# A change to a kernel

A Trainium2 kernel in raw Bass. Each change is traced through the code before it is run; then its result is given, and at the end why.

## The inputs

From the reference program:

~~~python
kernel_name = 'mk_gps_d4_gnn_r16_3df359'
~~~

The reference program's inputs, by name, type and shape:

~~~text
x: float32 [512, 768]
src: int32 [16384]
dst: int32 [16384]
L0_gnn_W1: float32 [768, 6144]
L0_gnn_a_src1: float32 [8, 768]
L0_gnn_a_dst1: float32 [8, 768]
L0_gnn_b1: float32 [6144]
L0_gnn_W2: float32 [6144, 768]
L0_gnn_a_src2: float32 [1, 768]
L0_gnn_a_dst2: float32 [1, 768]
L0_gnn_b2: float32 [768]
L0_mix_ln1_g: float32 [768]
L0_mix_ln1_b: float32 [768]
L0_mix_qkv_w: float32 [768, 2304]
L0_mix_qkv_b: float32 [2304]
L0_mix_w_orf: float32 [12, 64, 384]
L0_mix_proj_w: float32 [768, 768]
L0_mix_proj_b: float32 [768]
L0_mix_ln2_g: float32 [768]
L0_mix_ln2_b: float32 [768]
L0_mix_fc1_w: float32 [768, 3072]
L0_mix_fc1_b: float32 [3072]
L0_mix_fc2_w: float32 [3072, 768]
L0_mix_fc2_b: float32 [768]
L0_ffn_input_ids: int32 [1, 128]
L0_ffn_gate_w: float32 [768, 8]
L0_ffn_gate_bias: float32 [8]
L0_ffn_w1: float32 [8, 768, 192]
L0_ffn_w2: float32 [8, 192, 768]
L0_ffn_w3: float32 [8, 768, 192]
L0_ffn_w1s: float32 [768, 192]
L0_ffn_w2s: float32 [192, 768]
L0_ffn_w3s: float32 [768, 192]
L1_gnn_W1: float32 [768, 768]
L1_gnn_a_src1: float32 [8, 96]
L1_gnn_a_dst1: float32 [8, 96]
L1_gnn_b1: float32 [768]
L1_gnn_W2: float32 [768, 768]
L1_gnn_a_src2: float32 [1, 768]
L1_gnn_a_dst2: float32 [1, 768]
L1_gnn_b2: float32 [768]
L1_mix_ln_gamma: float32 [768]
L1_mix_ln_beta: float32 [768]
L1_mix_w_qkv: float32 [2304, 768]
L1_mix_w_proj: float32 [768, 768]
L1_mix_b_proj: float32 [768]
L1_ffn_fc1_w: float32 [192, 768]
L1_ffn_fc1_b: float32 [192]
L1_ffn_fc2_w: float32 [768, 192]
L1_ffn_fc2_b: float32 [768]
L1_ffn_gate_pair: float32 [6, 2, 768]
L1_ffn_atom_in_w: float32 [5, 192, 768]
L1_ffn_atom_in_b: float32 [5, 192]
L1_ffn_atom_out_w: float32 [5, 768, 192]
L1_ffn_atom_out_b: float32 [5, 768]
L1_ffn_balance_bias: float32 [6, 2]
L2_gnn_W: float32 [768, 768]
L2_gnn_b: float32 [768]
L2_mix_Wq: float32 [768, 768]
L2_mix_bq: float32 [768]
L2_mix_Wk: float32 [768, 768]
L2_mix_bk: float32 [768]
L2_mix_Wv: float32 [768, 768]
L2_mix_bv: float32 [768]
L2_mix_Wo: float32 [768, 768]
L2_mix_bo: float32 [768]
L2_ffn_shared_gate: float32 [768, 1536]
L2_ffn_shared_up: float32 [768, 1536]
L2_ffn_shared_down: float32 [1536, 768]
L2_ffn_routed_gate: float32 [3, 768, 1536]
L2_ffn_routed_up: float32 [3, 768, 1536]
L2_ffn_routed_down: float32 [3, 1536, 768]
L2_ffn_router_w: float32 [768, 3]
L2_ffn_routing_bias: float32 [3]
L3_gnn_W: float32 [768, 768]
L3_gnn_b: float32 [768]
L3_mix_qkv_w: float32 [768, 2304]
L3_mix_qkv_b: float32 [2304]
L3_mix_proj_w: float32 [768, 768]
L3_mix_proj_b: float32 [768]
L3_mix_fc1_w: float32 [768, 3072]
L3_mix_fc1_b: float32 [3072]
L3_mix_fc2_w: float32 [3072, 768]
L3_mix_fc2_b: float32 [768]
L3_mix_ln1_w: float32 [768]
L3_mix_ln1_b: float32 [768]
L3_mix_ln2_w: float32 [768]
L3_mix_ln2_b: float32 [768]
L3_ffn_router_w: float32 [768, 8]
L3_ffn_w1: float32 [8, 768, 192]
L3_ffn_b1: float32 [8, 192]
L3_ffn_w2: float32 [8, 192, 768]
L3_ffn_b2: float32 [8, 768]
~~~

## The kernel

This version passes the check below. Parts that the changes do not touch are left out, as marked.

~~~python
from contextlib import ExitStack, contextmanager
import concourse.bass as bass
import numpy as np
from concourse import mybir
F32 = mybir.dt.float32
F32R = mybir.dt.float32r
BF16 = mybir.dt.bfloat16
I32 = mybir.dt.int32
I16 = mybir.dt.int16
ALU = mybir.AluOpType
ACT = mybir.ActivationFunctionType
AX_X = mybir.AxisListType.X
P = 128
N = 512
D = 768
KC = D // P
NT = N // P
# ... lines 18 to 22 left out
GAT = 8
# ... lines 24 to 49 left out
class Side:
# ... lines 51 to 63 left out
    def loop(self, what, n):
        key = f"{what}/{self.name}"
        self.per = self.events.get(key, {})
        before, held = dict(self.seen), dict(self.pending)
# ... lines 68 to 107 left out
    "mlp3/act": {"tile_for_act": 6, "act_own": 6},
# ... lines 109 to 120 left out
def build(nc, t, out, only=None, LOOP_EVENTS={}):
# ... lines 122 to 130 left out
    with ctx:
# ... lines 132 to 141 left out
        aux = sb("aux", [P, 4, N])
        with ExitStack() as s:
            A, B, H = ((sb(f"{n}_hi", [P, KC, N], F32R, s), sb(f"{n}_lo", [P, KC, N], F32R, s)) for n in "ABH")
        exp_02, head_f, exp_1 = ((sb(f"{n}_0", [P, KC, N]), sb(f"{n}_1", [P, KC, N])) for n in ("exp_02", "head_f", "exp_1"))
# ... lines 146 to 152 left out
        row = sb("row", [P, N])
# ... lines 154 to 162 left out
        ident = sb("ident", [P, P])
        ones = sb("ones", [P, P])
        ones_r = sb("ones_r", [P, P], F32R)
        ones_b = sb("ones_b", [P, 2], BF16)
        nv = sb("nv", [P, 16, NT])
        al = sb("al", [P, 2, NT, GAT])
        gat_v = sb("gat_v", [P, 4, NT, GAT])
# ... lines 170 to 174 left out
        with ExitStack() as s:
            edge_w = [sb(f"edge_w{u}", [P, NT, N], F32, s) for u in range(2)]
# ... lines 177 to 211 left out
        ps = ctx.enter_context(nc.psum_tensor("ps", [P, 8, N], F32))
        scr_n = scr[:, :, :].rearrange("p k n -> p (k n)").rearrange("p (m d) -> p m d", m=NT)
        hidden = exp_1[0]
        counts_f = exp_02[0]
        spread = w1_ring[:, :, :].rearrange("p a d -> p (a d)")[:, 0:NT * N].rearrange("p (m n) -> p m n", m=NT)
# ... lines 217 to 223 stand in the diff
        def w1_slot(n):
            return w1_ring[:, n] if n < 4 else w1_last[:, :]
        W1_RING, W1_EARLY = 5, 4
# ... lines 227 to 244 left out
        w_high, w_split, w_used = sem("w_high"), sem("w_split"), sem("w_used")
# ... lines 246 to 258 left out
        logits_out, row_terms, row_sets = sem("logits_out"), sem("row_terms"), sem("row_sets")
        exps_merged, inv_made = sem("exps_merged"), sem("inv_made")
# ... lines 261 to 263 left out
        def _(sp):
# ... lines 265 to 270 left out
            for n, (first, count, whole, before) in enumerate(stretches):
# ... lines 272 to 275 left out
                freed, freed_turns = raw_used if whole else w_split, before + count
                with sp.Fori(1, count) as i:
                    for b in range(6):
                        sp.wait_ge(freed, i * 6 + (before * 6 + b - 5))
                        load(i + first, b)
        @block.gpsimd
        def _(pool):
            pool.memset(ident[:, :], 0.0).then_inc(pool_done, 1)
            pool.wait_ge(pool_done, 1)
            pool.affine_select(out=ident[:, :], in_=ident[:, :], compare_op=ALU.not_equal, fill=1.0, base=0,
# ... lines 286 to 289 left out
            pool.memset(ones_b[:, :], 1.0).then_inc(setup_done, 1)
            pool.memset(nv[:, :, :], 0.0).then_inc(setup_done, 1)
            def split(turn, n, b):
                pool.wait_ge(raw_in[b], turn * 16 + 16)
                if n > 0:
                    pool.wait_ge(w_used, n * 6 + (b - 5))
# ... lines 296 to 307 left out
        def _(pe):
            S = Side(pe, "pe", None, LOOP_EVENTS)
            S.pending = {}
            def use(b):
                if S.pending.get(b):
                    reader = S.pending.pop(b)
                    pe.wait_ge(bank_free[reader][b], S.due(bank_free[reader][b]))
            def done(mm, b, reader):
                mm.then_inc(tile_for[reader], 1)
                S.pending[b] = reader
            def blocks(n=1):
                pe.wait_ge(w_split, S.due(w_split, n))
            owed = [0]
            def blocks_used(n=1, last=True):
                if not last:
                    owed[0] += n
                    return
                pe.matmul(ps[0:2, 7, 0:2], ones_b[:, :], ones_b[:, :], start=True, stop=True,
                          skip_group_check=True).then_inc(w_used, n)
# ... lines 327 to 329 left out
            def whole_block_used(last=False):
                raw_owed[0] += 1
                if last:
                    raw_given_back(pe.matmul(ps[0:2, 7, 0:2], ones_b[:, :], ones_b[:, :], start=True, stop=True,
                                             skip_group_check=True))
# ... lines 335 to 340 left out
            def mm3(o, wh, wl, xh, xl, first, last):
                mm = pe.matmul(o, wh, xh, start=first, stop=False, skip_group_check=True)
                if owed[0]:
                    mm.then_inc(w_used, owed[0])
# ... lines 345 to 347 left out
            def tile_t(b, g, j, X, reader, chunks=range(KC), c0=0, c1=N, since=None, mid=None):
                use(b)
                for n, k in enumerate(chunks):
                    if since:
                        pe.wait_ge(dve_to_pe, since[k])
# ... lines 353 to 359 left out
            def turn_t(X, reader, since=None, last=True, staged=False, after=None, behind_chunk=None, halfway=None):
                if since:
                    blocks(3)
                    if staged:
                        pe.wait_ge(dve_to_pe, since[2])
                    for j in range(3):
                        use(j)
                    for k in range(KC):
                        pe.wait_ge(dve_to_pe, since[k])
                        for j in range(3):
                            mm = mm3(ps[:, j], w_hi[:, 0, j, k], w_lo[:, 0, j, k], X[0][:, k], X[1][:, k], k == 0, k == KC - 1)
                            if k == KC - 1:
                                done(mm, j, reader)
                        if behind_chunk:
                            behind_chunk(k)
                    blocks_used(3, False)
                    if after:
                        after(2)
                for g in range(1 if since else 0, 2):
                    for j in range(3):
                        blocks()
                        tile_t(3 * g + j, g, j, X, reader, mid=(lambda: halfway(3 * g + j)) if halfway else None)
                        blocks_used(1, last and g == 1 and j == 2)
                        if after:
                            after(3 * g + j)
            def turn_n(X, reader, mid=None, since=None, last=True):
                if since:
# ... lines 387 to 389 left out
                    for k in range(KC):
                        pe.wait_ge(dve_to_pe, since[k])
# ... lines 392 to 424 left out
            def norm(since=None):
                use(6)
                for j in range(KC):
                    if since:
                        pe.wait_ge(dve_to_pe, since[j])
                    elif j in S.pending:
                        pe.wait_ge(bank_free["dve"][j], S.seen.get(bank_free["dve"][j].name, 0) + 1)
                    mm = pe.matmul(ps[:, 6], ones[:, :], norm_src[0][:, j], start=j == 0, stop=j == KC - 1,
                                   skip_group_check=True)
                done(mm, 6, "dve")
                use(7)
                for j in range(KC):
                    pe.wait_ge(act_to_pe, S.due(act_to_pe))
                    mm = pe.matmul(ps[:, 7], ones[:, :], aux[:, j % 4], start=j == 0, stop=j == KC - 1,
                                   skip_group_check=True)
# ... lines 440 to 477 left out
            def gat_den():
                use(6)
                for m in range(NT):
                    pe.wait_ge(dve_to_pe, S.due(dve_to_pe))
                    pe.matmul(ps[:, 6], ones_r[:, :], e_hi[:, m], start=m == 0, stop=False, skip_group_check=True)
                    mm = pe.matmul(ps[:, 6], ones_r[:, :], e_lo[:, m], start=False, stop=m == NT - 1,
                                   skip_group_check=True)
# ... lines 485 to 501 left out
            def x_to_nodes(units):
                for u in units:
                    half, w = divmod(u, KC)
# ... lines 505 to 510 left out
            def head_den():
                use(7)
                for m in range(NT):
                    pe.wait_ge(e_split, S.due(e_split))
                    pe.matmul(ps[:, 7], ones_r[:, :], e_hi[:, m], start=m == 0, stop=False, skip_group_check=True)
                    mm = pe.matmul(ps[:, 7], ones_r[:, :], e_lo[:, m], start=False, stop=m == NT - 1,
                                   skip_group_check=True)
# ... lines 518 to 576 left out
            def linear_attention(X, what):
                with S.loop(what, 3) as i:
# ... lines 579 to 597 left out
                    for g in range(2):
                        pe.wait_ge(dve_to_pe, S.due(dve_to_pe))
                        use(6 + g)
                        for m in range(NT):
                            mm = pe.matmul(ps[:, 6 + g, 0:P + 2], k_n[:, g, m], v_n[:, g, m], start=m == 0, stop=m == NT - 1,
                                           skip_group_check=True)
# ... lines 604 to 613 left out
            def performer(X):
# ... lines 615 to 647 left out
                def keys_values(c, h):
                    use(6)
                    for r in range(3):
                        for m in range(NT):
                            mm = pe.matmul(ps[:, 6, r * 68:r * 68 + 66], k_feat[:, m, r * P:r * P + P],
                                           v_at(c // 3, m)[:, 2 * (c % 3) + h], start=m == 0, stop=m == NT - 1,
                                           skip_group_check=True)
# ... lines 655 to 701 left out
            def combine_rows():
                pe.wait_ge(dve_to_pe, S.due(dve_to_pe))
                use(6)
                for m in range(NT):
                    mm = pe.transpose(ps[0:16, 6, m * P:m * P + P], comb_n[:, m], ident[:, :])
                done(mm, 6, "dve")
            def experts(X, what, n, per_chunk):
                def expert(first):
                    turn_t(X, "act", normed, last=False)
                    if first:
                        combine_rows()
                    pe.wait_ge(dve_to_pe, S.due(dve_to_pe))
                    if not per_chunk:
                        use(6)
                        done(pe.matmul(ps[:, 6], sel_now[:, 0:P], comb_t[:, :], start=True, stop=True), 6, "dve")
                    for g in range(2):
                        for j in range(3):
                            blocks()
                            f = 3 * g + j
                            tile_t(f, g, j, X, "dve")
                            if per_chunk:
                                use(6)
                                done(pe.matmul(ps[:, 6], sel_now[:, f * P:f * P + P], comb_t[:, :], start=True, stop=True),
                                     6, "dve")
                            blocks_used(1, False)
                    turn_t(H, "dve", chunks_due())
                expert(True)
                with S.loop(what, n - 1):
                    expert(False)
            def transposes(src, reader, dst_tile_free=True):
                for j in range(KC):
                    use(j)
                    for m in range(NT):
                        mm = pe.transpose(ps[:, j, m * P:m * P + P], src(m, j), ident[:, :])
                    done(mm, j, reader)
            def degrees():
                pe.wait_ge(dve_to_pe, S.due(dve_to_pe))
                use(0)
                for m in range(NT):
                    mm = pe.matmul(ps[:, 0], ones[:, :], counts_f[:, m], start=m == 0, stop=m == NT - 1, skip_group_check=True)
                done(mm, 0, "dve")
            def to_nodes(src):
                for g in range(2):
                    for m in range(NT):
                        b = (4 * g + m) % 6
                        use(b)
                        for c in range(3):
                            mm = pe.transpose(ps[:, b, c * P:c * P + P], src[:, 3 * g + c, m * P:m * P + P], ident[:, :])
# ... lines 750 to 752 left out
            for e in range(EC):
                pe.wait_ge(hot_made, e + 1)
                for m in range(NT):
                    mm = pe.matmul(ps[:, m], hot[:, e % 4, 0, m * P:m * P + P], hot[:, e % 4, 1, :], start=e == 0,
                                   stop=e == EC - 1, skip_group_check=True)
# ... lines 758 to 762 left out
            for m in range(NT):
                use(4 + m % 2)
                for k in range(NT):
                    mm = pe.transpose(ps[:, 4 + m % 2, k * P:k * P + P], aux[:, k, m * P:m * P + P], ident[:, :])
# ... lines 767 to 770 left out
            def gat_logits():
                pe.wait_ge(u_split, S.due(u_split))
                use(6)
                for k in range(KC):
                    pe.wait_ge(dve_to_pe, plain[k])
# ... lines 776 to 788 stand in the diff
                pe.wait_ge(row_terms, half + 1)
# ... lines 790 to 806 stand in the diff
                    for m in range(NT):
                        t = 4 * g + m
                        b = (0, 1, 4, 5)[t % 4]
                        use(b)
                        c = slice(m * P, m * P + P)
# ... lines 812 to 820 stand in the diff
                for k in range(NT):
                    pe.wait_ge(dve_to_pe, S.due(dve_to_pe))
                for m in range(NT):
                    for k in range(NT):
                        mm = pe.matmul(ps[:, b, m * P:m * P + C2], e_one[h % 4](k)[:, m * P:m * P + P],
                                       head_n[k // 2][:, k % 2, h], start=k == 0, stop=k == NT - 1, skip_group_check=True)
# ... lines 827 to 830 left out
            def norm_of(src, since=None):
                norm_src[0] = src
                norm(since)
            ran = lambda p: p in parts
            if part("mix0"):
                turn_t(H, "dve", performer(B))
                norm_of(acc)
                for i in range(3):
                    turn_t(B, "act", None if i else normed, last=False)
                    for j in range(KC):
                        S.pending.pop(j)
                    turn_t(H, "dve", chunks_due(), staged=True)
                turn_t(B, "act", last=False, after=lambda f: attention_terms() if f == 3 else
# ... lines 844 to 846 left out
                turn_t(H, "dve", chunks_due(), last=False, staged=True,
                       after=lambda f: x_to_nodes(range(4 * f - 12, 4 * f - 8)) if f >= 3 else None,
                       behind_chunk=lambda k: head_rows() if k == 0 else None)
# ... lines 850 to 854 left out
                for h in range(GAT):
# ... lines 856 to 861 left out
                    if h + 1 < GAT:
                        turn_n(H, "dve", last=False)
# ... lines 864 to 869 left out
            if part("ffn0"):
                norm_of(x)
                router_t(A, R0, 8)
                experts(A, "experts0", 2, True)
                for j in range(2):
                    blocks()
                    tile_t(j, 0, j, A, "act")
                    blocks_used(1, False)
                pe.wait_ge(dve_to_pe, S.due(dve_to_pe))
                for j in range(2):
# ... lines 880 to 883 left out
                    blocks_used(1, False)
                blocks(2)
                for f in range(KC):
                    use(f)
                    for c in range(2):
# ... lines 889 to 891 left out
                        mm = mm3(ps[:, f], w[0], w[1], H[0][:, c], H[1][:, c], c == 0, c == 1)
                    done(mm, f, "dve")
                blocks_used(2)
            norm_src[0] = x
            plain = norm_twice()
# ... lines 897 to 920 stand in the diff
                    if h + 4 < GAT:
                        gat_head_rows(h + 4)
                unpend()
# ... lines 924 to 926 left out
                turn_n(H, "act", since=chunks_due())
# ... lines 928 to 931 left out
            if part("ffn1"):
# ... lines 933 to 935 left out
                for k in range(KC):
                    mm = pe.matmul(ps[:, 6, 0:30], ones[:, :], aux[:, k % 4, (k // 4) * 32:(k // 4) * 32 + 30],
                                   start=k == 0, stop=k == KC - 1, skip_group_check=True)
                done(mm, 6, "dve")
                turn = first_turn("ffn1")
                for n in range(2):
                    for f in range(KC):
# ... lines 943 to 946 left out
                        for k in range(KC):
                            if q == 0:
                                pe.wait_ge(dve_to_pe, normed[k])
                            mm = pe.matmul(ps[:, f, c], raw[:, f // 3, f % 3, k], acc[:, k, c], start=k == 0,
                                           stop=k == KC - 1, skip_group_check=True)
# ... lines 952 to 957 left out
                for n in range(2):
                    for f in range(KC):
                        whole_block(turn + 2 + n, f)
                        if n == 0:
                            use(f)
                            for k in range(2):
                                if f == 0:
                                    pe.wait_ge(act_to_pe, S.due(act_to_pe))
                                mm = pe.matmul(ps[:, f], raw[:, f // 3, f % 3, k], scr[:, k], start=k == 0, stop=k == 1,
                                               skip_group_check=True)
# ... lines 968 to 973 left out
                        for k in range(2, KC) if n == 0 else range(KC):
                            mm = pe.matmul(o, raw[:, f // 3, f % 3, k], scr[:, 3, (6 * n + k) * 8 - 16:(6 * n + k) * 8 - 8],
                                           start=k == (2 if n == 0 else 0), stop=k == KC - 1, skip_group_check=True)
# ... lines 977 to 979 left out
                for f in range(KC):
                    mm = pe.matmul(ps[:, 6, 96 + f * 8:104 + f * 8], atom_b[:, f * P:f * P + P], cls_w[:, :], start=True,
                                   stop=True, skip_group_check=True)
# ... lines 983 to 985 left out
            if part("gnn2"):
                turn_n(A, "act", since=normed)
                graph_t("dve", True)
            if part("mix2"):
                turn_t(H, "dve", linear_attention(A, "attention2"))
# ... lines 991 to 1004 left out
            if part("ffn3"):
# ... lines 1006 to 1041 left out
                for n in range(3):
                    if n == 0:
                        pe.wait_ge(act_to_pe, S.due(act_to_pe))
                    for f in range(KC):
                        whole_block(turn + 3 + n, f)
                        use(f)
                        for e in range(3 * n, min(3 * n + 3, 8)):
                            for h in range(2):
                                k, q = 2 * (e - 3 * n) + h, 2 * e + h
                                mm = pe.matmul(ps[:, f, e * 64:e * 64 + 64], raw[:, f // 3, f % 3, k],
                                               hidden[:, q // 8, q % 8 * 64:q % 8 * 64 + 64], start=h == 0, stop=h == 1,
                                               skip_group_check=True)
# ... lines 1054 to 1068 left out
        def _(act):
# ... lines 1070 to 1072 left out
            def freed(ins, b):
                ins.then_inc(bank_free["act"][b], 1)
                act.wait_ge(bank_free["act"][b], S.due(bank_free["act"][b]))
# ... lines 1076 to 1091 left out
            def norm(src, dst, X, beta=None):
# ... lines 1093 to 1098 left out
                act.activation(row[:, :], row[:, :], ACT.Sqrt).then_inc(act_to_dve, 1)
                if X:
                    for j in range(KC):
                        act.wait_ge(dve_to_act, S.due(dve_to_act))
                        bias = {"bias": col(beta, j)} if beta else {}
                        act.activation(X[0][:, j], dst[:, j], ACT.Identity, **bias).then_inc(act_to_dve, 1)
            def norm_twice(beta):
# ... lines 1106 to 1113 left out
                act.activation(row[:, :], row[:, :], ACT.Sqrt).then_inc(act_to_dve, 1)
                for j in range(KC):
                    act.wait_ge(dve_to_act, S.due(dve_to_act))
                    act.activation(B[0][:, j], acc[:, j], ACT.Identity, bias=col(beta, j)).then_inc(act_to_dve, 1)
# ... lines 1118 to 1130 left out
            def edge_weights():
                act.wait_ge(tile_for["act"], S.due(tile_for["act"], 2))
                for m in range(NT):
# ... lines 1134 to 1137 left out
                    e2 = act.activation(aux[:, q + 1], ps[:, 3], ACT.Exp, bias=nv[:, 3, m:m + 1])
                    if m < NT - 1:
                        e2.then_inc(act_to_dve, 1)
                    else:
                        freed(e2, 3)
# ... lines 1143 to 1145 left out
            def head_output(bias, from_psum=False):
                for s in range(KC + 1):
                    if s < KC:
# ... lines 1149 to 1155 left out
                        act.activation(aux[:, q], src, ACT.Exp, bias=bias(s))
                        r = act.activation(aux[:, q + 1], src, ACT.Relu, bias=bias(s))
# ... lines 1158 to 1162 left out
                    if s >= 1:
                        act.wait_ge(dve_to_act, S.due(dve_to_act))
                        act.activation(H[0][:, s - 1], scr[:, s - 1], ACT.Identity, bias=-1.0).then_inc(act_to_dve, 1)
# ... lines 1166 to 1189 left out
            def gelu_turn(i, slots=True):
                for j in range(KC):
# ... lines 1192 to 1195 left out
                    S.step(act.activation(ps[:, j], ps[:, j], ACT.Gelu_apprx_tanh, bias=col("L0_mix_fc1_b", i * KC + j)))
                    act.copy(H[0][:, j], ps[:, j]).then_inc(act_to_dve, 1)
# ... lines 1198 to 1202 left out
            def gat_feature(u):
                g, m = divmod(u, NT)
                b = (0, 1, 4, 5)[u % 4]
                act.wait_ge(tile_for["act"], S.due(tile_for["act"]))
                freed(act.copy(head_n[m // 2][:, m % 2, 4 * g:4 * g + 4, 0:C1],
# ... lines 1208 to 1219 stand in the diff
                freed(e2, b + 1)
                act.wait_ge(bank_free["act"][b], S.due(bank_free["act"][b]))
                mark(act_to_dve)
            def gat_scaled(h):
                accn = acc[:, :, :].rearrange("p k n -> p (k n)").rearrange("p (m d) -> p m d", m=NT)
                act.wait_ge(inv_made, h + 1)
                for m in range(NT):
                    ins = act.activation(accn[:, m, h * C1:h * C1 + C1], ps[:, h % 2, m * P:m * P + C1], ACT.Identity,
                                         scale=gat_inv[:, h % 2, m:m + 1])
                freed(ins, h % 2)
# ... lines 1230 to 1232 left out
            def head_weights(h):
                act.wait_ge(tile_for["act"], S.due(tile_for["act"], 2))
                for m in range(NT):
                    q = 2 * (m % 2)
                    e1 = act.activation(aux[:, q], ps[:, 6], ACT.Exp, bias=al[:, 0, m, h:h + 1])
                    if m == NT - 1:
                        freed(e1, 6)
                    e2 = act.activation(aux[:, q + 1], ps[:, 7], ACT.Exp, bias=nv[:, 3, m:m + 1])
                    if m < NT - 1:
                        e2.then_inc(exps_made, 1)
                    else:
                        freed(e2, 7)
# ... lines 1245 to 1251 left out
            def head_elu(h):
                for s in range(KC + 1):
                    if s < KC:
                        b = col("L0_gnn_b1", h * KC + s)
                        act.wait_ge(tile_for["act"], S.due(tile_for["act"]))
                        S.step(act.activation(elu_exp[:, s], ps[:, s], ACT.Exp, bias=b))
                        act.activation(ps[:, s], ps[:, s], ACT.Relu, bias=b).then_inc(act_to_dve, 1)
                    if s >= 1:
                        act.wait_ge(dve_to_act, S.due(dve_to_act))
                        act.activation(H[0][:, s - 1], ps[:, s - 1], ACT.Identity, bias=-1.0).then_inc(act_to_dve, 1)
            def x_nodes():
                for u in range(2 * KC):
                    half, w = divmod(u, KC)
                    o = x_n[:, :, :].rearrange("p m d -> p (m d)") if half == 0 else A[0][:, :, :].rearrange("p k n -> p (k n)")
# ... lines 1266 to 1268 left out
            def performer():
# ... lines 1270 to 1278 left out
                for s in range(-1, 2 * KC):
                    c, h = divmod(s, 2)
                    for m in range(NT if s >= 0 else 0):
                        act.wait_ge(tile_for["act"], S.due(tile_for["act"]))
                        freed(act.activation(k_feat[:, m], ps[:, 3 + bank, 0:ORF], ACT.Exp), 3 + bank)
# ... lines 1284 to 1317 left out
            def gelu_mlp(what, bias, func):
                with S.loop(what, 4) as i:
                    for j in range(KC):
                        act.wait_ge(tile_for["act"], S.due(tile_for["act"]))
                        S.step(act.activation(ps[:, j], ps[:, j], func, bias=col(bias, i * KC + j)))
                        act.copy(H[0][:, j], ps[:, j]).then_inc(act_to_dve, 1)
            def experts(what, n):
                with S.loop(what, n) as i:
                    gated_high(KC)
            def gated_high(chunks):
# ... lines 1328 to 1330 left out
                for j in range(chunks):
                    high(H[0][:, j], scr[:, j])
            def router_exp():
                act.wait_ge(dve_to_act, S.due(dve_to_act))
                act.activation(gate_s[:, 1], gate_s[:, 0], ACT.Exp).then_inc(act_to_dve, 1)
# ... lines 1336 to 1345 left out
            act.copy(ident_r[:, :], ident[:, :])
# ... lines 1347 to 1373 left out
            if "ffn0" in parts:
# ... lines 1375 to 1379 left out
                act.activation(gate_s[:, 2], gate_s[:, 1], ACT.Exp, scale=-1.0).then_inc(act_to_dve, 1)
# ... lines 1381 to 1389 left out
                experts("experts0", 2)
                act.wait_ge(w1_free, GAT_W1 + 1 + KC)
                act.copy(u_hi[:, :, :], u_all[:, :, :]).then_inc(u_high, 1)
                gated_high(2)
            norm_twice("L1_mix_ln_beta")
            if "mix1" in parts:
# ... lines 1396 to 1410 stand in the diff
                load_rows(ROW_L1B)
                act.wait_ge(dve_to_act, S.due(dve_to_act))
                features_n()
                edge_weights()
            if "ffn1" in parts:
# ... lines 1416 to 1421 left out
                act.activation(rt[:, 3, 0:6], rt[:, 2, 0:6], ACT.Exp).then_inc(act_to_dve, 1)
                for q in range(12):
                    act.wait_ge(tile_for["act"], S.due(tile_for["act"]))
                    b = col("L1_ffn_in_b", q)
                    if q < 2:
                        freed(act.activation(scr[:, q], ps[:, q], ACT.Gelu, bias=b), q)
                        mark(act_to_pe)
                    else:
                        freed(act.activation(scr[:, 2, q * 8 - 16:q * 8 - 8], ps[:, q % 6, 0:8], ACT.Gelu, bias=b), q % 6)
                mark(act_to_dve)
                act.wait_ge(dve_to_act, S.due(dve_to_act))
                act.activation(row[:, :], row[:, :], ACT.Sqrt).then_inc(act_to_dve, 1)
# ... lines 1434 to 1444 left out
            if "ffn2" in parts:
                norm(x, acc, A)
                act.wait_ge(dve_to_act, S.due(dve_to_act))
                act.activation(gate_s[:, 2, :, 0:3], gate_s[:, 1, :, 0:3], ACT.Exp, scale=-1.0).then_inc(act_to_dve, 1)
                act.dma_start(sel[0:16, :], t["sel2"]).then_inc(sel_in, 16)
                experts("experts2", 8)
# ... lines 1451 to 1460 left out
            if "ffn3" in parts:
# ... lines 1462 to 1471 left out
                act.activation(gate_s[:, 2], gate_s[:, 1], ACT.Exp).then_inc(act_to_dve, 1)
# ... lines 1473 to 1477 left out
                for q in range(16):
                    act.wait_ge(tile_for["act"], S.due(tile_for["act"]))
                    c, c0 = slice(q % 8 * 64, q % 8 * 64 + 64), 64 * (q // 2)
                    freed(act.activation(hidden[:, q // 8, c], ps[:, q % 6, c0:c0 + 64], ACT.Gelu_apprx_tanh,
                                         bias=col("L3_ffn_b1", q)), q % 6)
# ... lines 1483 to 1499 left out
        def _(dve):
# ... lines 1501 to 1504 left out
            def freed(ins, b):
                ins.then_inc(bank_free["dve"][b], 1)
                dve.wait_ge(bank_free["dve"][b], S.due(bank_free["dve"][b]))
# ... lines 1508 to 1545 left out
            def norm_twice(src, eps, eps_2, gamma, beta):
# ... lines 1547 to 1569 left out
                for j in range(KC):
                    dve.tensor_tensor(acc[:, j], scr[:, j], row[:, :], ALU.mult).then_inc(dve_to_act, 1)
# ... lines 1572 to 1574 left out
            def first_norm(e):
# ... lines 1576 to 1610 left out
                if e % 3 == 1 and 0 <= j < KC:
                    dve.tensor_tensor(acc[:, j], scr[:, j], row[:, :], ALU.mult).then_inc(dve_to_act, 1)
# ... lines 1613 to 1742 left out
            def aggregated():
                for s in range(KC + 1):
                    if s < KC:
                        dve.wait_ge(tile_for["dve"], S.due(tile_for["dve"]))
                        dve.tensor_tensor(ps[:, s], ps[:, s], row[:, :], ALU.mult).then_inc(dve_to_act, 1)
# ... lines 1748 to 1777 left out
            def add_t(dst, bias=None, tiles=range(KC)):
                for j in tiles:
                    dve.wait_ge(tile_for["dve"], S.due(tile_for["dve"]))
                    if bias:
                        ins = dve.scalar_tensor_tensor(out=dst[:, j], in0=ps[:, j], scalar=col(bias, j), in1=dst[:, j],
                                                       op0=ALU.add, op1=ALU.add)
                    else:
                        ins = dve.tensor_tensor(dst[:, j], ps[:, j], dst[:, j], ALU.add)
                    freed(ins, j)
# ... lines 1787 to 1815 left out
            def performer():
# ... lines 1817 to 1846 left out
                def out_low(c):
                    dve.wait_ge(act_to_dve, S.due(act_to_dve))
                    dve.tensor_tensor(H[1][:, c], aux[:, 3], H[0][:, c], ALU.subtract).then_inc(dve_to_pe, 1)
# ... lines 1850 to 1871 left out
            def proj(bias):
                attention_vectors(range(W1_EARLY - 1))
                for j in range(KC):
                    dve.wait_ge(tile_for["dve"], S.due(tile_for["dve"]))
                    freed(dve.scalar_tensor_tensor(out=acc[:, j], in0=ps[:, j], scalar=col(bias, j), in1=acc[:, j],
# ... lines 1877 to 1879 left out
            def linear_attention(what, eps):
# ... lines 1881 to 1886 left out
                with S.loop(what, 3) as i:
                    for g in range(2):
                        c = bass.ds(i * 256 + g * P, P)
                        for half in range(2):
                            b = 3 * g + 1 + half
                            dve.wait_ge(tile_for["dve"], S.due(tile_for["dve"]))
                            for m in range(2):
                                o = m * 256
                                dve.tensor_tensor(aux[:, half, m * P:m * P + P], ps[:, b, o:o + P], rows[:, 0, c], ALU.add)
                                ins = dve.tensor_tensor(v_n[:, g, 2 * half + m, 0:P], ps[:, b, o + P:o + 2 * P],
# ... lines 1897 to 1899 left out
                        for half in range(2):
                            dve.wait_ge(act_to_dve, S.due(act_to_dve))
                            dve.scalar_tensor_tensor(
                                out=k_n[:, g, 2 * half:2 * half + 2].rearrange("p m c -> p (m c)"),
                                in0=scr[:, 2 + half, 0:256], scalar=1.0, in1=scr[:, 2 + half, 256:512], op0=ALU.min,
# ... lines 1905 to 1913 left out
                    for g in range(2):
                        dve.wait_ge(tile_for["dve"], S.due(tile_for["dve"], 2))
                        freed(dve.tensor_scalar(row[:, :], ps[:, 3 * g + 1], eps, None, ALU.add), 3 * g + 1)
                        S.step(dve.reciprocal(row[:, :], row[:, :]))
                        freed(dve.tensor_tensor(aux[:, 2 + g], ps[:, 3 * g], row[:, :], ALU.mult), 3 * g)
                        mark(dve_to_act)
                    for g in range(2):
                        dve.wait_ge(act_to_dve, S.due(act_to_dve))
                        f = bass.ds(2 * i + g, 1)
                        dve.tensor_tensor(H[1][:, f].rearrange("p o n -> p (o n)"), aux[:, 2 + g],
                                          H[0][:, f].rearrange("p o n -> p (o n)"), ALU.subtract).then_inc(dve_to_pe, 1)
                mark(rows_free)
            def gelu_mlp(what, bias):
                for j in range(KC):
                    ins = dve.scalar_tensor_tensor(out=x[:, j], in0=acc[:, j], scalar=col(bias, j), in1=x[:, j],
                                                   op0=ALU.add, op1=ALU.add)
                S.step(ins)
                with S.loop(what, 4) as i:
                    for j in range(KC):
                        low(H, j, ps[:, j])
                    add_t(x)
            def experts(what, n, limit, per_chunk, beside=None):
                def expert(i):
                    dve.tensor_copy(sel_now[:, :], sel[:, bass.ds(i * D, D)]).then_inc(dve_to_pe, 1) if per_chunk else \
                        dve.tensor_copy(sel_now[:, 0:P], sel[:, bass.ds(i * P, P)]).then_inc(dve_to_pe, 1)
# ... lines 1939 to 1944 stand in the diff
                        else:
                            dve.wait_ge(tile_for["dve"], S.due(tile_for["dve"]))
                            freed(dve.tensor_tensor(scr[:, j], scr[:, j], ps[:, j], ALU.mult), j)
                            dve.tensor_tensor(scr[:, j], scr[:, j], row[:, :], ALU.mult).then_inc(dve_to_act, 1)
                        if j >= 1:
# ... lines 1950 to 1956 stand in the diff
                        expert(i)
                else:
                    with S.loop(what, n) as i:
                        expert(i)
            def gat_vectors(blocks):
                for k in blocks:
                    if k == 0:
                        dve.wait_ge(rows_in, S.due(rows_in, 16))
                    dve.wait_ge(w1_in[k % 4], (w1_loads(k % 4) + k // 4 + 1) * 16)
                    for r in range(2):
                        product = flat[:, r * D:r * D + D]
                        S.step(dve.tensor_tensor(product, w1_ring[:, k % 4], rows[:, r], ALU.mult))
                        ins = dve.tensor_reduce(u_all[:, k, r * GAT:r * GAT + GAT], product.rearrange("p (h c) -> p h c", h=GAT),
                                                AX_X, ALU.add)
                        if r == 0:
                            S.step(ins)
                    ins.then_inc(w1_free, 1)
                    dve.wait_ge(w1_free, GAT_W1 + 2 + k)
                if KC - 1 in blocks:
                    mark(rows_free)
            most, total, top, src_02 = (gat_v[:, n] for n in range(4))
            def gat_logits():
# ... lines 1979 to 1988 stand in the diff
                for m in range(NT):
                    ins = dve.tensor_tensor_reduce(scr[:, m], ps[:, 6 + h % 2], no_edge[:, m], 1.0, -3e38, ALU.add, ALU.max,
                                                   most[:, m, h:h + 1])
                freed(ins, 6 + h % 2)
            def gat_terms(half):
                c = slice(4 * half, 4 * half + 4)
                S.step(dve.tensor_tensor(total[:, :, c], al[:, 1, :, c], most[:, :, c], ALU.add))
                S.step(dve.scalar_tensor_tensor(out=top[:, :, c], in0=total[:, :, c], scalar=0.2, in1=total[:, :, c], op0=ALU.mult,
                                                op1=ALU.max))
                dve.tensor_tensor(gat_r[:, half, :, 0:4], al[:, 1, :, c], top[:, :, c], ALU.subtract)
                S.step(dve.scalar_tensor_tensor(out=gat_r[:, half, :, 4:8], in0=al[:, 1, :, c], scalar=0.2, in1=top[:, :, c],
                                                op0=ALU.mult, op1=ALU.subtract))
                mark(row_terms)
            def gat_targets(half, b):
                dve.wait_ge(tile_for["dve"], S.due(tile_for["dve"]))
                freed(dve.tensor_copy(aux[0:8, 2 + half], ps[0:8, b]), b)
                mark(row_sets)
            def gat_weights(h):
                for m in range(NT + 1):
# ... lines 2008 to 2014 stand in the diff
                        dve.scalar_tensor_tensor(out=e, in0=e, scalar=1.0, in1=counts[:, m - 1], op0=ALU.min, op1=ALU.mult)\
                           .then_inc(dve_to_pe, 1)
            def gat_inverse(h):
                inv = gat_inv[:, h % 2]
                dve.wait_ge(tile_for["dve"], S.due(tile_for["dve"]))
                S.step(dve.tensor_scalar(inv, ps[:, h % 2, :].rearrange("p (m c) -> p m c", m=NT)[:, :, C1], 1e-16, None, ALU.add))
                dve.reciprocal(inv, inv).then_inc(inv_made, 1)
# ... lines 2022 to 2043 left out
            def router_logits(n):
                dve.wait_ge(tile_for["dve"], S.due(tile_for["dve"]))
                freed(dve.tensor_copy(row[0:n, :], ps[0:n, 6]), 6)
# ... lines 2047 to 2083 left out
            if "mix0" in parts:
# ... lines 2085 to 2091 left out
                for i in range(3):
                    for j in range(KC):
                        low(H, j, ps[:, j])
# ... lines 2095 to 2099 left out
                for j in range(3):
                    low(H, j, ps[:, j])
# ... lines 2102 to 2104 left out
                for r in range(2):
                    ins = dve.tensor_copy(al[:, r], ps[:, 6, 0:64].rearrange("p (m r h) -> p m r h", m=NT, r=2)[:, :, r])
                freed(ins, 6)
                head_source(0)
                low(H, 3, ps[:, 3])
                head_rows(0)
                low(H, 4, ps[:, 4])
                low(H, 5, ps[:, 5])
# ... lines 2113 to 2116 left out
                add_t(x)
# ... lines 2118 to 2148 left out
            if "ffn0" in parts:
# ... lines 2150 to 2157 left out
                dve.scalar_tensor_tensor(out=gate_s[:, 5], in0=gate_s[:, 0], scalar=0.0, in1=gate_s[:, 4], op0=ALU.max,
                                         op1=ALU.add).then_inc(dve_to_act, 1)
                dve.wait_ge(act_to_dve, S.due(act_to_dve))
                for m in range(NT):
# ... lines 2162 to 2169 stand in the diff
                S.step(dve.tensor_tensor(gat_sel[0:16], ones[0:16, :].unsqueeze(1).to_broadcast([16, GAT, P]),
                                         ident[0:16, 0:GAT].unsqueeze(2).to_broadcast([16, GAT, P]), ALU.mult))
                for j in range(2):
                    clamped(j, j, 10.0)
                for j in range(2):
                    low(H, j, scr[:, j])
                add_t(x)
            norm_twice(x, 1e-5, 1e-5, "L1_mix_ln_gamma", "L1_mix_ln_beta")
            if "mix1" in parts:
                linear_attention("attention1", 1e-6)
                for v in head_n:
# ... lines 2181 to 2208 stand in the diff
                features_n(lambda m: terms(sn, m))
                source_row()
                target_rows()
                edge_weights()
# ... lines 2213 to 2501 left out
~~~

## The check

Each version is built for the chip and then run in the instruction-level simulator with its race detector on. The run must end, and the outputs must be finite and agree with the reference within bounds. A version can fail by a data race, a semaphore race, a deadlock, NaN or inf, wrong values, a read of memory that it has not written, or a refusal by the build. The simulator fills memory that was never written with NaN and refuses most reads of bytes that still belong to an earlier tile.

## Change 1, to the kernel above

~~~diff
--- before.py
+++ after.py
@@ -217,7 +217,9 @@
         elu_exp = exp_02[1]
         gat_sel = w1_ring[:, :, :].rearrange("p a d -> p (a d)")[:, NT * N:NT * N + GAT * P].rearrange("p (h c) -> p h c", h=GAT)
         e_one = [lambda m: edge_w[0][:, m], lambda m: exp_1[0][:, m], lambda m: exp_1[1][:, m], lambda m: spread[:, m]]
-        e_slope = [lambda m: edge_w[1][:, m], lambda m: exp_1[m // 2][:, 4 + m % 2]]
+        e_slope = [lambda m: edge_w[1][:, m], lambda m: exp_1[m // 2][:, 4 + m % 2], lambda m: exp_02[0][:, m],
+                   lambda m: exp_02[1][:, m]]
+        slope_of = [0, 1, 0, 1, 2, 3, 0, 1]
         GAT_W1 = GAT * KC
         x_n_lo = A[0][:, :, :].rearrange("p k n -> p (k n)").rearrange("p (m d) -> p m d", m=NT)
         diag = scr[:, 4:6].rearrange("p a n -> p (a n)").rearrange("p (m c) -> p m c", m=NT)
@@ -776,13 +778,14 @@
                     mm = mm3(ps[0:2 * GAT, 6], u_hi[:, k], u_lo[:, k], A[0][:, k], A[1][:, k], k == 0, k == KC - 1)
                 done(mm, 6, "dve")
             def gat_terms():
-                pe.wait_ge(logits_out, 1)
-                use(7)
-                for m in range(NT):
-                    mm = pe.transpose(ps[:, 7, m * 16:m * 16 + 16], row[0:16, m * P:m * P + P], ident[0:16, 0:16])
-                done(mm, 7, "dve")
+                use(5)
+                for m in range(NT):
+                    mm = pe.transpose(ps[:, 5, m * 16:m * 16 + 16], row[0:16, m * P:m * P + P], ident[0:16, 0:16])
+                done(mm, 5, "dve")
             def gat_source(h):
                 b = 6 + h % 2
+                if h == 0:
+                    pe.wait_ge(logits_out, 1)
                 use(b)
                 done(pe.matmul(ps[:, b], gat_sel[0:16, h], row[0:16, :], start=True, stop=True), b, "dve")
             def gat_targets(half, b):
@@ -790,17 +793,14 @@
                 use(b)
                 for m in range(NT):
                     mm = pe.transpose(ps[0:8, b, m * P:m * P + P], gat_r[:, half, m], ident[:, :])
-                    if owed[0]:
-                        mm.then_inc(w_used, owed[0])
-                        owed[0] = 0
-                        mm = None
                 done(mm, b, "dve")
             def gat_head_rows(h):
                 pe.wait_ge(row_sets, h // 4 + 1)
                 for r in range(2):
                     b = (6 if h % 2 else 2) + r
                     use(b)
-                    done(pe.matmul(ps[:, b], gat_sel[0:8, 4 * r + h % 4], aux[0:8, 2 + h // 4], start=True, stop=True), b, "act")
+                    mm = pe.matmul(ps[:, b], gat_sel[0:8, 4 * r + h % 4], aux[0:8, 2 + h // 4], start=True, stop=True)
+                    done(mm, b, "act")
             def gat_features(between):
                 for g in range(2):
                     blocks(3)
@@ -812,9 +812,13 @@
                         for k in range(KC):
                             mm = mm3(ps[:, b, 0:384].rearrange("p (j c) -> p j c", j=3), A[0][:, k, c], A[1][:, k, c],
                                      w_hi[:, g, :, k], w_lo[:, g, :, k], k == 0, k == KC - 1)
+                        if t == 2 * NT - 1:
+                            pe.matmul(ps[0:2, b, 384:386], ones_b[:, :], ones_b[:, :], start=True, stop=True,
+                                      skip_group_check=True).then_inc(w_used, 3)
                         done(mm, b, "act")
                         between(t)
-                    blocks_used(3, False)
+                    if g == 0:
+                        blocks_used(3, False)
             def gat_product(h):
                 b = h % 2
                 use(b)
@@ -897,24 +901,34 @@
             if part("mix1"):
                 since = linear_attention(B, "attention1")
                 gat_logits()
-                turn_t(H, "dve", since, last=False,
-                       behind_chunk=lambda k: gat_terms() if k == 3 else gat_source(k - 4) if k >= 4 else None,
-                       halfway=lambda f: gat_source(f - 1))
+                def beside_projection(f, half=False):
+                    if (f, half) == (4, True):
+                        gat_source(4)
+                        gat_source(5)
+                    if (f, half) == (5, True):
+                        gat_targets(0, 1)
+                    if (f, half) == (5, False):
+                        gat_source(6)
+                        gat_source(7)
+                        gat_head_rows(0)
+                def behind_chunk(k):
+                    if k == 3:
+                        gat_source(0)
+                        gat_source(1)
+                        gat_terms()
+                    if k == 5:
+                        gat_source(2)
+                        gat_source(3)
+                turn_t(H, "dve", since, last=False, behind_chunk=behind_chunk, after=beside_projection,
+                       halfway=lambda f: beside_projection(f, True))
             if part("gnn1"):
                 def beside_features(t):
-                    if t == 0:
-                        gat_targets(0, 7)
-                        gat_source(5)
                     if t == 1:
-                        gat_head_rows(0)
-                        gat_source(6)
-                    if t == 2:
-                        gat_source(7)
-                    if t in (3, 5):
-                        gat_head_rows(t // 2)
+                        gat_targets(1, 4)
+                    if t in (1, 2):
+                        gat_head_rows(t)
                 gat_features(beside_features)
                 gat_head_rows(3)
-                gat_targets(1, 4)
                 pe.wait_ge(act_to_pe, S.due(act_to_pe))
                 for h in range(GAT):
                     gat_product(h)
@@ -1208,12 +1222,13 @@
                                ps[:, b, 0:384].rearrange("p (h c) -> p h c", h=4)), b)
             def gat_exps(h):
                 b = 6 if h % 2 else 2
-                if h >= 2:
-                    act.wait_ge(exps_merged, NT * (h - 1))
+                before = [u for u in range(h) if slope_of[u] == slope_of[h]]
+                if before:
+                    act.wait_ge(exps_merged, NT * (before[-1] + 1))
                 act.wait_ge(tile_for["act"], S.due(tile_for["act"], 2))
                 for m in range(NT):
                     e1 = act.activation(e_one[h % 4](m), ps[:, b], ACT.Exp, bias=al[:, 0, m, h:h + 1])
-                    e2 = act.activation(e_slope[h % 2](m), ps[:, b + 1], ACT.Exp, bias=gat_v[:, 3, m, h:h + 1])
+                    e2 = act.activation(e_slope[slope_of[h]](m), ps[:, b + 1], ACT.Exp, bias=gat_v[:, 3, m, h:h + 1])
                     if m < NT - 1:
                         e2.then_inc(act_to_dve, 1)
                 e1.then_inc(bank_free["act"][b], 1)
@@ -1396,15 +1411,17 @@
                 load_rows(ROW_KV1)
                 linear_attention("attention1", "zero")
             if "gnn1" in parts:
+                gat_exps(0)
                 for u in range(2 * NT):
                     gat_feature(u)
-                    if u in (1, 3, 5):
-                        gat_exps(u // 2)
+                    if u in (1, 2):
+                        gat_exps(u)
                 mark(act_to_pe)
-                for h in range(3, GAT):
+                gat_exps(3)
+                for h in range(4, GAT):
                     gat_exps(h)
-                    gat_scaled(h - 3)
-                for h in range(GAT - 3, GAT):
+                    gat_scaled(h - 4)
+                for h in range(GAT - 4, GAT):
                     gat_scaled(h)
                 mark(act_to_pe)
                 head_output(lambda j: col("L1_gnn_b1", j), True)
@@ -1939,6 +1956,8 @@
                     if not per_chunk:
                         dve.wait_ge(tile_for["dve"], S.due(tile_for["dve"]))
                         freed(dve.tensor_copy(row[:, :], ps[:, 6]), 6)
+                    if beside:
+                        beside(2 * i)
                     for j in range(KC):
                         if per_chunk:
                             clamped(j, j, limit)
@@ -1950,7 +1969,7 @@
                             low(H, j - 1, scr[:, j - 1])
                     low(H, KC - 1, scr[:, KC - 1])
                     if beside:
-                        beside(i)
+                        beside(2 * i + 1)
                     add_t(x)
                 if beside:
                     for i in range(n):
@@ -1979,10 +1998,11 @@
                 dve.wait_ge(tile_for["dve"], S.due(tile_for["dve"]))
                 freed(dve.tensor_copy(row[0:16, :], ps[0:16, 6]), 6)
                 mark(logits_out)
+            def gat_logit_columns():
                 dve.wait_ge(tile_for["dve"], S.due(tile_for["dve"]))
                 for r in range(2):
-                    ins = dve.tensor_copy(al[:, r], ps[:, 7, 0:64].rearrange("p (m r h) -> p m r h", m=NT, r=2)[:, :, r])
-                freed(ins, 7)
+                    ins = dve.tensor_copy(al[:, r], ps[:, 5, 0:64].rearrange("p (m r h) -> p m r h", m=NT, r=2)[:, :, r])
+                freed(ins, 5)
                 S.step(dve.tensor_scalar(src_02, al[:, 0], 0.2, None, ALU.mult))
             def gat_maxima(h):
                 dve.wait_ge(tile_for["dve"], S.due(tile_for["dve"]))
@@ -2008,7 +2028,8 @@
                     if m < NT:
                         e = e_one[h % 4](m)
                         dve.wait_ge(act_to_dve, S.due(act_to_dve))
-                        dve.tensor_tensor(e, e, e_slope[h % 2](m), ALU.max).then_inc(exps_merged, 1)
+                        dve.scalar_tensor_tensor(out=e, in0=e, scalar=1.0, in1=e_slope[slope_of[h]](m), op0=ALU.min, op1=ALU.max)\
+                           .then_inc(exps_merged, 1)
                     if m >= 1:
                         e = e_one[h % 4](m - 1)
                         dve.wait_ge(exps_merged, S.due(exps_merged))
@@ -2162,8 +2183,7 @@
                     ins = dve.tensor_tensor(gate_s[:, 10, m], gate_s[:, 6, m], vecs[:, V_GATE:V_GATE + 8], ALU.add)
                 S.step(ins)
                 combine(8, gate_s[:, 6], gate_s[:, 10])
-                gat_vectors(range(4))
-                experts("experts0", 2, 10.0, True, lambda i: gat_vectors(range(4, KC)) if i == 0 else None)
+                experts("experts0", 2, 10.0, True, lambda n: gat_vectors((range(4), range(4, KC))[n]) if n < 2 else None)
                 dve.tensor_copy(sel_now[:, 0:2 * P], sel[:, 2 * D:2 * D + 2 * P]).then_inc(dve_to_pe, 1)
                 dve.wait_ge(u_high, S.due(u_high))
                 dve.tensor_tensor(u_lo[:, :, :], u_all[:, :, :], u_hi[:, :, :], ALU.subtract).then_inc(u_split, 1)
@@ -2181,28 +2201,28 @@
                     dve.memset(v[:, :, :, C1:C2], 1.0)
                 gat_logits()
                 gat_maxima(0)
+                gat_maxima(1)
+                gat_logit_columns()
                 add_t(x, "L1_mix_b_proj", range(3))
-                gat_maxima(1)
                 gat_maxima(2)
-                for f in range(3, KC):
-                    add_t(x, "L1_mix_b_proj", [f])
-                    if f < KC - 1:
-                        gat_maxima(f)
-                    if f == 3:
-                        gat_terms(0)
+                gat_maxima(3)
+                gat_terms(0)
+                add_t(x, "L1_mix_b_proj", [3])
+                gat_maxima(4)
+                gat_maxima(5)
+                add_t(x, "L1_mix_b_proj", [4])
+                gat_targets(0, 1)
+                add_t(x, "L1_mix_b_proj", [5])
             if "gnn1" in parts:
-                gat_targets(0, 7)
-                for h in range(5, GAT):
-                    gat_maxima(h)
+                gat_maxima(6)
+                gat_maxima(7)
                 gat_terms(1)
-                gat_weights(0)
-                gat_weights(1)
                 gat_targets(1, 4)
-                for h in range(2, GAT):
+                for h in range(GAT):
                     gat_weights(h)
-                    if h >= 3:
-                        gat_inverse(h - 3)
-                for h in range(GAT - 3, GAT):
+                    if h >= 2:
+                        gat_inverse(h - 2)
+                for h in range(GAT - 2, GAT):
                     gat_inverse(h)
                 head_output(True)
                 mark(dve_to_act)
~~~

### Trace

1. The hunks, in order.
   - `e_slope` gains `exp_02[0]` and `exp_02[1]`; a `slope_of` table is added.
   - PE `gat_terms` moves from bank 7 to bank 5 and loses its wait; `gat_source(0)` takes `logits_out`.
   - `gat_targets` loses the `owed` flush; `gat_head_rows` is only rewrapped.
   - `gat_features` adds a `ones_b` matmul into bank b, columns 384:386, with `w_used` +3 at t = 7.
   - The PE schedule beside the projection and the features is reordered.
   - ACT `gat_exps` has a new `exps_merged` wait; the exps and scaled order changes.
   - DVE `experts` calls `beside` twice; `gat_logit_columns` is split off; the merge becomes min then max; the maxima, targets and inverse order changes; `gat_vectors(range(4))` moves into expert 0.

2. Does the new slope storage hold live data? `A, B, H` are allocated inside an ExitStack that closes, and `exp_02, head_f, exp_1` follow with the same shapes, so `exp_02` plausibly lies on A. A is read by `gat_features` as `A[0][:, k, c]`. The first writer is `gat_exps(4)`, which waits for two `tile_for["act"]` counts from `gat_head_rows(4)`. PE issues that after `gat_product(0)`, after all eight feature tiles, and the Trainium skill (TensorE page) says matmuls complete in program order. No printed later line of gnn1 reads A. Each `exp_02` slice is written by e2 before the merge reads it. This closes.

3. `exps_merged` by numbers. h=2: before=[0], wait 4. h=3: before=[1], wait 8. h=4 and h=5: no wait, slots 2 and 3 are new. h=6: before=[0,2], wait 12. h=7: before=[1,3], wait 16. One merge per m gives 4 per head, so each wait covers the last reader of its slope slot. `e_one[0]` at h=4 was last read by `gat_product(0)`, ahead of `gat_head_rows(4)`. This closes.

4. Does the DVE consume tiles in PE order? PE: logits; at k=3 source 0, source 1, terms; at k=5 `done` for banks 0, 1, 2, then source 2, 3; tile 3; sources 4, 5 within tile 4, then tile 4; targets(0,1) within tile 5, then tile 5; sources 6, 7. DVE: logits, maxima 0, 1, columns, add_t 0 to 2, maxima 2, 3, terms(0), add_t 3, maxima 4, 5, add_t 4, targets, add_t 5, maxima 6, 7. These match. `row_terms` 1 is marked before add_t 3, so the PE wait in tile 5 can be met.

5. Banks. `gat_terms` uses 5, freed by `gat_logit_columns` before tile 5. Targets(0,1) uses bank 1, freed by add_t. `gat_head_rows(0)` uses 2 and 3, both freed by add_t. Targets(1,4) uses bank 4 after add_t 4, and feature t=2 on bank 4 waits its DVE release. Head rows 1 take 6 and 7 after maxima 6 and 7. `gat_terms` still follows `logits_out`, since `gat_source(0)` stands before it on PE.

6. ACT order. PE posts head 0, features 0, 1, head 1, feature 2, head 2, features 3 to 7, head 3. ACT takes exps 0, features 0, 1, exps 1, feature 2, exps 2, features 3 to 7, exps 3. These match. exps 0 reads `al` and `src_02`, written before `row_sets` is marked, which `gat_head_rows(0)` awaited.

7. Is there a cycle in the tail? `gat_product(2)` needs bank 0 freed by scaled(0), which needs inverse(0), on DVE after weights 2, which needs exps 2. exps 4 precedes scaled(0) and needs head rows 4, after product 0 only. exps 6 needs merges of head 2 and head rows 6 after product 2; scaled(0) is ahead of it. weights 7 needs exps 7, head rows 7, product 3, scaled(1). Everything points backwards, so no cycle. `gat_inv[0]` is rewritten by inverse(2) only after product(2), which followed scaled(0).

8. Values of the merge: max(min(e,1), s), then min(.,1) times counts. This equals min(max(e,s),1) times counts. `gat_vectors(range(4))` stays on DVE inside expert 0, before blocks 4 and 5, with the same w1 counts; n=2 and 3 do nothing. The buffer `flat` has its definition left out, so nothing is claimed on it.

9. `w_used`. The projection's last owed 1 is flushed by the first `mm3` of the features; g=0 leaves 3, flushed by the first `mm3` of g=1; g=1 gives 3 through the new matmul at t=7. Total 7, as before, and no flush is needed in `gat_targets`.

10. Is the new matmul ordered with the reader of its bank? At t = 7, b = (0,1,4,5)[3] = 5. PE issues the last `mm3`, whose result is `mm`, then `pe.matmul(ps[0:2, b, 384:386], ones_b...)`, and then `done(mm, b, "act")`. `done` runs `mm.then_inc(tile_for[reader], 1)`, so the increment sits on the `mm3` matmul, which stands before the ones matmul. ACT's `gat_feature(7)` waits only for that count and reads `ps[:, 5, 0:384]` on all 128 partitions. The ones matmul increments only `w_used`, which ACT does not await. Nothing makes ACT's read follow it.

11. Do disjoint columns settle it? 384:386 and 0:384 share no byte, and the cleared bits do no harm to finished sums. But the Trainium skill's PSUM page says that a TensorE write and a ScalarE read on one bank and 32-partition quadrant collide even on disjoint columns. Rows 0:2 and 0:128 share quadrant 0 of bank 5. The earlier code put w_used on a following matmul of its own tile instead, so it had no such write.

12. Weighing: order, waits, storage reuse and counts close. The one open access is the ones matmul into bank 5 after the increment that releases bank 5 to ACT. It is unordered on every schedule, though byte-disjoint, so a checker that works by bytes alone would let it through. The forecast is a PSUM bank conflict, reported as a data race.

Verdict before the run: it fails with a data race (chance of passing: 36 in 100).

### Result

The version failed with a data race.

~~~text
PsumBankConflict: PSUM bank conflict (core 0): Activation READ(ps) and the earlier PE WRITE(ps) both use PSUM bank 5, partitions 0-31, and nothing orders them: the earlier instruction is PE instruction #6738 and engine Activation is only synchronized with PE instructions through #6737.
Prior Instruction I-10301 :  PE Matmult out=[dt.float32@ps_set+2944:[[4096, 2], [1, 2]]] in=[dt.bfloat16@ones_b_set:[[2, 128], [1, 2]], dt.bfloat16@ones_b_set:[[2, 128], [1, 2]]] start_tensor_calc=True stop_tensor_calc=True tile_size=(128, 32) tile_position=(0, 0)  update:S[w_used]+=3
Current Instruction I-15680 : ACT TensorCopy wait:S[tile_for_act]>=228 out=[dt.float32@head_f_1_set+1176:[[3072, 128], [98, 4], [1, 96]]] in=[dt.float32@ps_set+2560:[[4096, 128], [1, 384]]]  update:S[bank_free_by_act5]++1
~~~

## Trying a fix

Step 10 found this fault. PE #6738 is the `ones_b` matmul at `ps_set+2944`, bank 5, columns 384:386. #6737, the last product, carries the `tile_for["act"]` count that `gat_feature(7)` awaits. The repair must put that count on the last PE write to bank 5.

~~~diff
--- before.py
+++ after.py
@@ -814,6 +814,7 @@
                                      w_hi[:, g, :, k], w_lo[:, g, :, k], k == 0, k == KC - 1)
                         if t == 2 * NT - 1:
-                            pe.matmul(ps[0:2, b, 384:386], ones_b[:, :], ones_b[:, :], start=True, stop=True,
-                                      skip_group_check=True).then_inc(w_used, 3)
+                            mm.then_inc(w_used, 3)
+                            mm = pe.matmul(ps[0:2, b, 384:386], ones_b[:, :], ones_b[:, :], start=True, stop=True,
+                                           skip_group_check=True)
                         done(mm, b, "act")
                         between(t)
~~~

The last product now gives `w_used` its 3, after every read of the weights, and `done` marks the `ones_b` matmul, so ACT waits for PE's last write to bank 5. Each matmul carries one increment, and all totals stay. Columns 0:384 keep their sums. The remaining risk is a second fault behind this one, in the reordered tail, the new slope slots or the left-out `flat`; the printed orders and counts close, so a pass is likely. Chance of passing: 77 in 100.

The patched version passed the check.

The pass confirms the ordering on bank 5; the patched version was not run on a chip. The patch cures the fault and gives up no part of the change: `w_used` moves one matmul earlier, and ACT's last feature read waits for one small matmul more. "The repair must" is too strong, since carrying the 3 on a matmul elsewhere could also do. That `mm` is the last product rests on `mm3`'s left-out lines.

## Why change 1 failed

The deciding rule is in the Trainium skill's PSUM page: a TensorE write and a ScalarE read have to be kept apart by bank and quadrant, not by address.

Before the change, `gat_targets(1, 4)`, called after the features, sent out the owed 3 on its first transpose. That transpose wrote the tile's own bank after `use(b)`, and `done` marked the last transpose of the same tile. No PE write to a feature tile's bank therefore came between its count and ACT's read.

On a chip, the skill says a TensorE write overlapping a ScalarE read of one bank and quadrant raises `PSUM_COLLISION` and can corrupt the read. Nothing prevents that overlap in the failing version; whether so short a write meets the read in time is not run.

The trace in hindsight. Steps 10 and 11 decided it, and both match the message.

The `exps_merged` waits of 12 for h=6 and 16 for h=7, and the owed total 1 + 3 + 3 = 7, hold when recounted. The patched version keeps that total.

Step 12's doubt, that a checker working by bytes alone would let it through, is settled: this check goes by bank and partitions. Step 2 rests partly on left-out lines for the storage of `exp_02`, as its "plausibly" admits; the patched version leaves `e_slope` and `slope_of` unchanged, so they pass this check there.

To carry over. When a small matmul is added only to carry a semaphore increment, check that it does not follow, on PE, the matmul whose count releases its PSUM bank to the reader, unless PE first waits for that reader to give the bank back. Writing unused columns of that bank does not make it safe in a shared 32-partition quadrant.
